# A change to a kernel

A Trainium2 kernel in raw Bass. Each change is traced through the code before it is run; then its result is given, and at the end why.

## The inputs

From the reference program:

~~~python
kernel_name = 'mk_vit_tower_d2_tok_img768_r4_dcd939'
~~~

The reference program's inputs, by name, type and shape:

~~~text
x: float32 [8, 3, 128, 128]
L0_tok_W: float32 [192, 768]
L0_tok_b: float32 [192]
L0_attn_w_inp: float32 [1, 192, 576]
L0_attn_b_inp: float32 [576]
L0_attn_w_out: float32 [1, 192, 192]
L0_attn_b_out: float32 [192]
L0_attn_omega: float32 [16, 16]
L0_ffn_Wg: float32 [192, 4]
L0_ffn_bg: float32 [4]
L0_ffn_Wge: float32 [4, 192, 8]
L0_ffn_bge: float32 [4, 8]
L0_ffn_W1: float32 [32, 192, 768]
L0_ffn_b1: float32 [32, 768]
L0_ffn_W2: float32 [32, 768, 192]
L0_ffn_b2: float32 [32, 192]
L1_attn_Wq: float32 [192, 192]
L1_attn_bq: float32 [192]
L1_attn_Wk: float32 [192, 192]
L1_attn_bk: float32 [192]
L1_attn_Wv: float32 [192, 192]
L1_attn_bv: float32 [192]
L1_attn_Wo: float32 [192, 192]
L1_attn_bo: float32 [192]
L1_ffn_gate_weight: float32 [8, 192]
L1_ffn_gate_bias: float32 [8]
L1_ffn_w1: float32 [8, 128, 192]
L1_ffn_w2: float32 [8, 192, 128]
L1_ffn_w3: float32 [8, 128, 192]
L1_ffn_sw1: float32 [128, 192]
L1_ffn_sw2: float32 [192, 128]
L1_ffn_sw3: float32 [128, 192]
~~~

## The kernel

This version passes the check below. Parts that the changes do not touch are left out, as marked.

~~~python
import math
from contextlib import ExitStack, nullcontext
import numpy as np
import concourse.bass as bass
from concourse import mybir
F32 = mybir.dt.float32
I32 = mybir.dt.int32
U32 = mybir.dt.uint32
F16 = mybir.dt.float16
ALU = mybir.AluOpType
ACT = mybir.ActivationFunctionType
X = mybir.AxisListType.X
P = 128
NIMG, NCH, IMG, PATCH = 8, 3, 128, 16
SIDE = IMG // PATCH
SEQ = SIDE * SIDE
TOK = NIMG * SEQ
NT = TOK // P
IPT = P // SEQ
D = 192
# ... lines 21 to 23 left out
H, HD = 12, 16
HPAD = 32
# ... lines 26 to 31 left out
G, EG = 4, 8
NE = G * EG
HID = 768
KH = HID // P
PICKS = 4
NOV = (TOK * PICKS) // P - 1
XW = D + DB
RING = 4
STEPS = 8
ROUNDS = NE // STEPS
OV_ROUNDS = -(-NOV // STEPS)
# ... lines 43 to 57 left out
def shape_constants():
    c = np.zeros((P, NCONST), np.float32)
    def put(name, a):
        c[:, CONST[name][0]:CONST[name][1]] = a
    row = np.arange(P)
    pos = row % SEQ
    put("ident", np.eye(P))
    put("causal", np.arange(SEQ)[None, :] >= pos[:, None])
    put("future", -BIG * (np.arange(SEQ)[None, :] > pos[:, None]))
    half = D // 2
    freq = (1.0 / (np.float32(10000.0) ** (np.arange(half, dtype=np.float32) * np.float32(2.0) / np.float32(D)))).astype(np.float32)
    ang = pos.astype(np.float32)[:, None] * freq[None, :]
    put("rope_cos", np.repeat(np.cos(ang), 2, axis=1))
    put("rope_sin", np.stack([-np.sin(ang), np.sin(ang)], axis=2).reshape(P, D))
    put("before", row[:, None] < row[None, :])
    put("earlier", EG - np.arange(EG)[None, :])
    put("place", 1 + np.arange(P)[None, :])
    put("ones", 1.0)
# ... lines 76 to 82 stand in the diff
    put("rfm_eps", RFM_EPS)
    return c
def columns(w, twice=False):
    out = np.zeros((P, 2, w.shape[1]), np.float32)
# ... lines 87 to 90 left out
def rows_of(v):
    return np.broadcast_to(v[None, :], (P, v.shape[0]))
def by_parity(v):
    return np.repeat(v.reshape(NPAIR, 2, HD).transpose(1, 0, 2).reshape(2, D // 2), SEQ, axis=0)
def packed(*parts):
    return np.ascontiguousarray(np.concatenate([np.asarray(a, np.float32).reshape(a.shape[0], -1) for a in parts], axis=1))
# ... lines 97 to 127 left out
def vit_tower(nc, dram, consts, out, dbg=None):
    es = ExitStack()
    with es:
        def sb(name, shape, dt=F32):
            return es.enter_context(nc.sbuf_tensor(name, shape, dt))
        def sem(name):
            return es.enter_context(nc.semaphore(name))
        xn_rows = nc.dram_tensor("xn_rows", (TOK, XW), F32).ap()
        y_picks = nc.dram_tensor("y_picks", (PICKS * TOK, D), F32).ap()
# ... lines 137 to 145 left out
        def views(tile, *shapes):
            out, at = [], 0
            for shape in shapes:
                n = math.prod(shape)
                v = tile[:, at:at + n]
                out.append(v.rearrange("p (a b) -> p a b", a=shape[0]) if len(shape) == 2 else v)
                at += n
# ... lines 153 to 159 left out
        wqkT0, wv0, wo0 = views(attn0_w, (3, D + 1), (2, D), (2, D))
        wqkv1, wo1, bqk1, bv1, bo1 = views(attn1_in, (2, 3 * D), (2, D), (2 * D,), (D // 2,), (D,))
        wroute, broute, b1T, gate_wT, gate_b = views(route_in, (2, G + NE), (G + NE,), (KH, NE + OVPAD), (2, E1), (E1,))
        b1_rows, b2_rows = expert_rows[:, 0:HID], expert_rows[:, HID:HID + D]
# ... lines 164 to 169 stand in the diff
        mv = sb("mv", [P, NT, 2])
        rstd = sb("rstd", [P, NT, 1])
        xn = sb("xn", [P, NT, XW])
        xnT = sb("xnT", [P, 2, TOK])
        qk_pad = sb("qk_pad", [P, NT, 2 * H, HPAD])
        qk_padT = sb("qk_padT", [P, NT, 2 * HB, P])
        foff = sb("foff", [P, NT, 2 * H])
        fmax = sb("fmax", [P, NT, 1])
        fexp = sb("fexp", [P, NT, 2 * H, HD])
        turned = sb("turned", [P, NT, 2 * D])
# ... lines 180 to 185 stand in the diff
        att = sb("att", [P, NT, XW])
        attT = sb("attT", [P, NT, 2, P])
        ggl, gel = sb("ggl", [P, NT, G]), sb("gel", [P, NT * G, EG])
        work_g, work_e = sb("work_g", [P, NT, G]), sb("work_e", [P, NT * G, EG])
# ... lines 190 to 194 left out
        gates = sb("gates", [P, 2, NT * (1 + G)])
        gate_sum = sb("gate_sum", [P, NT * (1 + G)])
        group_gate = sb("group_gate", [P, 2, NT, G])
        comb = sb("comb", [P, NT, NE])
        combT = sb("combT", [NE, TOK])
# ... lines 200 to 211 left out
        pick_g, pick_e = sb("pick_g", [P, 2, NT, G]), sb("pick_e", [P, 2, NT, NE])
        pick_gates = sb("pick_gates", [P, PICKS, NT, G])
        pick_w = sb("pick_w", [P, PICKS * NT])
# ... lines 215 to 223 left out
        y_back = qk_padT[:, :, :, :].rearrange("p t j n -> p t (j n)").rearrange("p t (k d) -> p t k d", k=PICKS)
        score, biased = sb("score", [P, NT, E1]), sb("biased", [P, NT, E1])
        group_sum, shut = sb("group_sum", [P, NT, G]), sb("shut", [P, NT, G])
        chosen_1 = [pick_e[:, r, 0, :].rearrange("p (t e) -> p t e", t=NT) for r in range(2)]
        score_sum, cw = sb("score_sum", [P, NT]), sb("cw", [P, NT, E1])
        rope_swap = after_probs.rearrange("p (t n) -> p t n", t=NT)
        silu = after_probs[:, 0:2 * TOK].rearrange("p (b n) -> p b n", b=2)
        gated = after_probs[:, 2 * TOK:4 * TOK].rearrange("p (b n) -> p b n", b=2)
        ps = es.enter_context(nc.psum_tensor("ps", [P, 8, BANK], F32))
        x_in_dma = [sem(f"x_in_dma{t}") for t in range(NT)]
# ... lines 234 to 239 stand in the diff
        omega_step, omega_sb = sem("omega_step"), sem("omega_sb")
        w_feat_mm, w_feat_sb = sem("w_feat_mm"), sem("w_feat_sb")
        v_mm, v_sb = sem("v_mm"), sem("v_sb")
        qk_mm, feat_centred, qk_pad_ready = sem("qk_mm"), sem("feat_centred"), sem("qk_pad_ready")
        rope_sum = sem("rope_sum")
        qk_padT_mm, qk_padT_sb = sem("qk_padT_mm"), sem("qk_padT_sb")
        scores_mm, scores_read, centred, probs_exp = sem("scores_mm"), sem("scores_read"), sem("centred"), sem("probs_exp")
        probsT_mm, probsT_sb = sem("probsT_mm"), sem("probsT_sb")
        att_mm, att_ready, attT_mm, attT_sb, proj_mm = sem("att_mm"), sem("att_ready"), sem("attT_mm"), sem("attT_sb"), sem("proj_mm")
        route_dma, xn_dma = sem("route_dma"), sem("xn_dma")
        logits_mm, chosen_ready, counts_mm, count_col_mm = sem("logits_mm"), sem("chosen_ready"), sem("counts_mm"), sem("count_col_mm")
        tables_ready, onehot_ready, ids_mm, ids_sb = sem("tables_ready"), sem("onehot_ready"), sem("ids_mm"), sem("ids_sb")
        pool_may = sem("pool_may")
        gates_centred, gates_exp, comb_ready = sem("gates_centred"), sem("gates_exp"), sem("comb_ready")
# ... lines 254 to 260 stand in the diff
        y_back_dma = [sem(f"y_back_dma{t}") for t in range(NT)]
        ffn_dma = sem("ffn_dma")
        qk_biased, rope_cos_part = sem("qk_biased"), sem("rope_cos_part")
        gate_mm, score_ready = sem("gate_mm"), sem("score_ready")
        up1_mm, silu_done, gated_ready, down1_mm, summed = sem("up1_mm"), sem("silu_done"), sem("gated_ready"), sem("down1_mm"), sem("summed")
        dve_step = sem("dve_step")
        out_dma = sem("out_dma")
        ident = const("ident")
        def number_of_ov_tiles(engine):
            engine.wait_ge(tile_info_ready, TILE_INFO)
            return engine.value_load(ov_tiles[0:1, 0:1], min_val=0, max_val=NOV)
        def where_tile(engine, tiles, ov_round, step):
            if ov_round is None or (isinstance(ov_round, int) and ov_round * STEPS + step < 0):
                return nullcontext()
            return engine.If(tiles > ov_round * STEPS + step)
        def is_overflow(ov_round, step):
            return ov_round is not None and not (isinstance(ov_round, int) and ov_round * STEPS + step < 0)
        def expert_of(engine, i, ov_round, step):
            if not is_overflow(ov_round, step):
                return i * STEPS + step
            return engine.value_load(tile_expert[0:1, bass.ds(ov_round * STEPS + step, 1)], min_val=0, max_val=NE - 1)
        def rounds(engine, body):
            body(0, None, True, None)
            with engine.Fori(1, ROUNDS - 1) as i:
# ... lines 285 to 294 stand in the diff
        def _(sp):
            for t in range(NT):
                sp.dma_start(patchesT[:, t].rearrange("p k n -> p (k n)"), dram["patches"][:, t * KP * P:(t + 1) * KP * P]).then_inc(x_in_dma[t], 16)
            sp.dma_start(attn0_rows[:, :], dram["attn0_rows"]).then_inc(attn0_rows_dma, 16)
            sp.dma_start(attn0_w[:, :], dram["attn0_w"]).then_inc(attn0_dma, 16)
            sp.dma_start(attn1_in[:, :], dram["attn1_in"]).then_inc(attn1_dma, 16)
            sp.dma_start(route_in[:, :], dram["route_in"]).then_inc(route_dma, 16)
            sp.dma_start(expert_rows[:, :], dram["expert_rows"]).then_inc(route_dma, 16)
            def load_expert(e, u, done):
                sp.dma_start(expert_w[:, u, :], dram["experts"][bass.ds(e, 1), :, :].rearrange("a p n -> (a p) n")).then_inc(done, 16)
            for u in range(RING):
                load_expert(u, u, w_dma[u])
            sp.dma_start(ffn1[:, :], dram["ffn1_in"]).then_inc(ffn_dma, 16)
            sp.wait_ge(xn_ready, 2 * NT)
            sp.dma_start(xn_rows.rearrange("(t p) d -> p t d", p=P), xn[:, :, :]).then_inc(xn_dma, 16)
            def feed(i, ov_round, first, tiles):
                for u in range(STEPS):
                    with where_tile(sp, tiles, ov_round, u):
                        with where_tile(sp, tiles, ov_round, u + RING):
                            sp.wait_ge(down_mm, i * STEPS + u + 1)
                            load_expert(expert_of(sp, i, ov_round, u + RING), u % RING, w_dma[u % RING])
# ... lines 316 to 324 stand in the diff
        @block.gpsimd
        def _(pool):
            pool.memset(qk_pad[:, :, :, HD:HPAD], 0.0).then_inc(pads_zeroed, 1)
# ... lines 328 to 338 left out
            pool.tensor_copy(row_codes[:, :, :, 0], const("token").unsqueeze(2).to_broadcast([P, NT, NE])).then_inc(tables_ready, 1)
            pool.wait_ge(attn0_rows_dma, 16)
            for a in range(2):
# ... lines 342 to 346 left out
                for t in range(NT):
                    pool.wait_ge(h_ready, h_round * NT + t + 1)
                    pool.tensor_tensor(hb[:, t], h[:, t], bo[a][:, :], ALU.add).then_inc(hb_ready, 1)
                if a == 0:
                    def gather(i, u, first=False):
# ... lines 352 to 356 left out
                        pool.indirect_dma_start(out=x_rows[:, x_u, :], out_offset=None, in_=xn_rows,
                                                in_offset=bass.IndirectOffsetOnAxis(ap=row_ids[:, u % STEPS, 0:1], axis=0),
                                                bounds_check=TOK - 1, oob_is_err=False).then_inc(x_dma[x_u], 16)
                    def send(i, ov_round, first, tiles):
                        for u in range(STEPS):
                            with where_tile(pool, tiles, ov_round, u):
                                with where_tile(pool, tiles, ov_round, u + IDS_AHEAD):
                                    gather(i, u + IDS_AHEAD)
                                pool.wait_ge(y_ready, i * STEPS + u + 1)
                                pool.sem_inc(pool_may, 1)
                                pool.indirect_dma_start(out=y_picks, out_offset=bass.IndirectOffsetOnAxis(ap=row_ids[:, u, 1:2], axis=0),
                                                        in_=y_rows[:, u % RING, :], in_offset=None,
                                                        bounds_check=PICKS * TOK - 1, oob_is_err=False).then_inc(y_dma[u % RING], 16)
# ... lines 370 to 374 left out
                else:
                    for t in range(NT):
                        pool.wait_ge(qk_biased, t + 1)
                        pool.tensor_tensor(fexp[:, t].rearrange("p h f -> p (h f)").rearrange("p (m n) -> p m n", m=2),
                                           turned[:, t].rearrange("p (m n) -> p m n", m=2),
                                           const("rope_cos").unsqueeze(1).to_broadcast([P, 2, D]), ALU.mult).then_inc(rope_cos_part, 1)
        @block.scalar
        def _(act):
# ... lines 383 to 385 left out
            def turned_tokens(r):
                act.wait_ge(moments, (r + 1) * NT)
                act.activation(rstd[:, :, 0], mv[:, :, 1], ACT.Sqrt, bias=const("ln_eps")).then_inc(deviation, 1)
                for t in range(NT):
                    act.wait_ge(xnT_mm, r * NT + t + 1)
                    act.copy(xnT[:, :, t * P:(t + 1) * P], ps[:, TOKENS_BANK[r > 0][t], 0:2 * P].rearrange("p (c n) -> p c n", c=2)).then_inc(xnT_sb, 1)
            act.wait_ge(w_feat_mm, 1)
            for c, rows in ((0, slice(0, P)), (1, slice(0, DB + 1))):
                w = ps[rows, 4 + c, 0:3 * (P + P // HD)].rearrange("p (b n) -> p b n", b=3)
                act.copy(w_feat[rows, c, 0:2 * D].rearrange("p (b n) -> p b n", b=3), w[:, :, 0:P]).then_inc(w_feat_sb, 1)
                act.copy(w_feat[rows, c, 2 * D:].rearrange("p (b n) -> p b n", b=3), w[:, :, P:]).then_inc(w_feat_sb, 1)
# ... lines 397 to 400 left out
            def features_turned(t):
                act.wait_ge(qk_padT_mm, t + 1)
                bank = TURN_BANK[0][t]
# ... lines 404 to 412 left out
            def attention_out(a):
                for t in range(NT):
                    act.wait_ge(attT_mm, NT * a + t + 1)
                    act.copy(attT[:, t], ps[:, 2 * t + 1, 0:2 * P].rearrange("p (c n) -> p c n", c=2)).then_inc(attT_sb, 1)
# ... lines 417 to 427 left out
            def attention(a):
                for t in range(NT):
                    act.wait_ge(qk_padT_mm, NT * a + t + 1)
                    bank = TURN_BANK[a][t]
                    act.copy(qk_padT[:, t].rearrange("p (b j) n -> p b (j n)", b=2), ps[:, bank:bank + 2, 0:HB * P]).then_inc(qk_padT_sb, 1)
                for t in range(NT):
                    act.wait_ge(centred, t + 1)
                    act.activation(probs[:, t].rearrange("p h k -> p (h k)"), probs[:, t].rearrange("p h k -> p (h k)"),
                                   ACT.Exp, scale=float(HD) ** -0.5).then_inc(probs_exp, 1)
                for t in range(NT):
                    act.wait_ge(probsT_mm, t + 1)
                    act.copy(probsT[:, t].rearrange("p (b j) n -> p b (j n)", b=2), ps[:, 2 * t:2 * t + 2, 0:NPAIR // 2 * P]).then_inc(probsT_sb, 1)
# ... lines 440 to 443 left out
            act.activation(gates[:, 1, :], gates[:, 1, :], ACT.Exp).then_inc(gates_exp, 1)
            def gelus(i, ov_round, first, tiles):
                for u in range(STEPS):
                    tile = i * STEPS + u
                    if first and u == 1:
                        act.wait_ge(ov_mm, 1)
                        act.copy(b1T[:, :, NE:NE + NOV], ps[:, 7, 256:256 + KH * NOV].rearrange("p (c e) -> p c e", c=KH)).then_inc(b1T_sb, 1)
                        act.copy(tile_expert[0:1, 0:NOV], ps[0:1, 7, 384:384 + NOV]).then_inc(tile_info_ready, 1)
                    with where_tile(act, tiles, ov_round, u):
                        act.wait_ge(up_mm, tile + 1)
                        for c in range(KH):
# ... lines 455 to 463 stand in the diff
            act.wait_ge(gate_mm, 1)
            act.activation(score[:, :, :].rearrange("p (t b) e -> p b t e", b=2), ps[:, 4:8:2, 0:NT // 2 * E1].rearrange("p b (t e) -> p b t e", e=E1),
                           ACT.Sigmoid).then_inc(score_ready, 1)
            def silus(n, u, first=False):
                act.wait_ge(up1_mm, n + 1)
                if not first:
# ... lines 470 to 473 left out
            silus(2, 0)
            with act.Fori(1, N1 // 2) as i:
                silus(2 * i + 1, 1)
# ... lines 477 to 482 stand in the diff
                for k in range(KP):
                    last = nc.tensor.matmul(ps[:, t, 0:D], patchesT[:, t, k, :], wtokT[:, k, :],
                                            start=(k == 0), stop=(k == KP - 1))
# ... lines 486 to 488 left out
            for c, cols in ((0, slice(0, P)), (1, slice(P, D + 1))):
                for b in range(3):
                    last = nc.tensor.matmul(ps[0:cols.stop - cols.start, 4 + c, b * (P + P // HD):(b + 1) * (P + P // HD)],
                                            wqkT0[:, b, cols], omega_bd[:, :], start=True, stop=True)
            last.then_inc(w_feat_mm, 1)
            def turn_tokens(r):
                for t in range(NT):
                    pe.wait_ge(xn_ready, r * NT + t + 1)
                    for c in range(2):
                        last = nc.tensor.transpose(ps[:, TOKENS_BANK[r > 0][t], c * P:(c + 1) * P], xn[:, t, c * P:(c + 1) * P], ident)
# ... lines 499 to 539 left out
            def scores_by_key(t):
                for j in range(HB):
                    for b in range(IPT):
                        for i in range(HG):
                            rows, cols, half = slice(i * HPAD, i * HPAD + HD), slice(b * SEQ, (b + 1) * SEQ), slice(i % 2 * SEQ, (i % 2 + 1) * SEQ)
# ... lines 545 to 547 left out
            def attention_0():
# ... lines 549 to 573 left out
                for t in range(NT):
                    pe.wait_ge(scores_read, t + 1)
                    for b in range(IPT):
                        for g in range(2):
                            for j in range(HB):
                                pair = 2 * j + g
# ... lines 580 to 583 left out
            def attention(a):
                for t in range(NT):
                    pe.wait_ge(qk_pad_ready, NT * a + t + 1)
                    if TURN_BANK[a][t] in TURN_BANK[a][:t]:
                        pe.wait_ge(qk_padT_sb, NT * a + TURN_BANK[a].index(TURN_BANK[a][t]) + 1)
# ... lines 589 to 591 left out
                for t in range(NT):
# ... lines 593 to 599 left out
                    for i in range(HG):
                        for j in range(HB):
                            for b in range(IPT):
                                rows, cols = slice(i * HPAD, i * HPAD + HD), slice(b * SEQ, (b + 1) * SEQ)
# ... lines 604 to 639 left out
            nc.tensor.matmul(seen[:, 0:NT], const("before"), chosen[:, :, :], start=True, stop=False)
# ... lines 641 to 648 left out
            def ids_in(i, step, ov_round=None):
                tile, b = i * STEPS + step, step % 2
# ... lines 651 to 656 left out
                last.then_inc(ids_mm, 1)
            def rows_in(i, u):
                b, x_u = u % 2, u % RING
                pe.wait_ge(x_dma[x_u], 16 * (i * (STEPS // RING) + u // RING + 1))
                for c in range(2):
                    last = nc.tensor.transpose(ps[:, b, c * P:(c + 1) * P], x_rows[:, x_u, c * P:(c + 1) * P], ident)
                last.then_inc(rowsT_mm, 1)
            def up_in(i, u):
                buf, w_u = u % 2, u % RING
                pe.wait_ge(w_dma[w_u], 16 * (i * (STEPS // RING) + u // RING + 1))
                pe.wait_ge(rowsT_sb, i * STEPS + u + 1)
                for half in range(2):
                    for c in range(KH // 2):
                        nc.tensor.matmul(ps[:, 2 + 2 * buf + half, c * P:(c + 1) * P], w1[:, w_u, (c + 3 * half) * P:(c + 3 * half + 1) * P],
                                         x_rowsT[:, buf, 0, :], start=(c == 0), stop=False, skip_group_check=True)
                for c in range(KH // 2):
                    for half in range(2):
                        rows = slice(half * DB, (half + 1) * DB)
                        last = nc.tensor.matmul(ps[:, 2 + 2 * buf + half, c * P:(c + 1) * P], w1_tail[rows, w_u, c * P:(c + 1) * P],
                                                x_rowsT[rows, buf, 1, :], start=False, stop=True, skip_group_check=True)
                last.then_inc(up_mm, 1)
            def experts(i, ov_round, first, tiles):
                for u in range(STEPS):
                    with where_tile(pe, tiles, ov_round, u):
                        with where_tile(pe, tiles, ov_round, u + 1):
                            up_in(i, u + 1)
                        with where_tile(pe, tiles, ov_round, u + IDS_AHEAD):
                            ids_in(i, u + IDS_AHEAD, ov_round)
                        with where_tile(pe, tiles, ov_round, u + 2):
                            rows_in(i, u + 2)
                        if first and u == 0:
                            pe.wait_ge(ov_onehot_ready, 1)
                            for c in range(KH):
                                nc.tensor.matmul(ps[:, 7, 256 + c * NOV:256 + (c + 1) * NOV], b1_rows[:, c * P:(c + 1) * P], ov_onehot[:, :], start=True, stop=True)
                            nc.tensor.matmul(ps[0:1, 7, 384:384 + NOV], const("row", NE), ov_onehot[:, :], start=True, stop=True).then_inc(ov_mm, 1)
# ... lines 692 to 697 stand in the diff
                        for c in range(KH):
                            last = nc.tensor.matmul(ps[:, 6 + u % 2, 0:D], hidden[:, u % 2, c, :], w2[:, u % RING, c, :], start=(c == 0), stop=(c == KH - 1))
                        last.then_inc(down_mm, 1)
# ... lines 701 to 706 left out
            rows_in(0, 1)
            up_in(0, 0)
            pe.wait_ge(extra_col_ready, 1)
# ... lines 710 to 724 stand in the diff
                for t in (pair, pair + 1):
                    pe.wait_ge(xnT_sb, 2 * NT + (NT if t == 3 else t + 1))
                    nc.tensor.matmul(ps[:, t, 0:2 * D], xnT[:, 0, t * P:(t + 1) * P], wqkv1[:, 0, 0:2 * D], start=True, stop=False)
                for t in (pair, pair + 1):
# ... lines 729 to 774 left out
        def _(dve):
            steps = [0]
            def step(ins):
                steps[0] += 1
                ins.then_inc(dve_step, 1)
                return steps[0]
            def after(n):
                dve.wait_ge(dve_step, n)
            def layer_norm(r):
                dve.wait_ge(deviation, r + 1)
                after(step(dve.reciprocal(rstd[:, :, 0], rstd[:, :, 0])))
                for t in range(NT):
                    ins = dve.tensor_scalar(xn[:, t, 0:D], h[:, t], mv[:, t, 0:1], rstd[:, t], ALU.subtract, ALU.mult)
                    if r == 0:
                        ins.then_inc(xn_ready, 1)
                        continue
                    dve.tensor_scalar(xn[:, t, D:XW], h[:, t, DA:D], mv[:, t, 0:1], rstd[:, t], ALU.subtract, ALU.mult).then_inc(xn_ready, 1)
            def token_moments(r, t):
                dve.wait_ge(h_ready, r * NT + t + 1)
                after(step(dve.bn_stats(stats[:, t], h[:, t])))
                dve.bn_aggr(mv[:, t], stats[:, t]).then_inc(moments, 1)
            def values_out(a):
                for g in range(2):
                    dve.wait_ge(v_mm, 2 * a + g + 1)
                    for q in range(2):
                        rows = slice(q * SEQ, (q + 1) * SEQ)
                        dve.tensor_tensor(v_bd[rows, 4 * g:4 * g + 4, :, q * VW:q * VW + HD],
                                          ps[rows, 6 + g, 0:2 * D].rearrange("p (b j d) -> p b j d", b=4, d=HD),
                                          bv1[rows, :].rearrange("p (j d) -> p j d", d=HD).unsqueeze(1).to_broadcast([SEQ, 4, NPAIR, HD]),
                                          ALU.add).then_inc(v_sb, 1)
            def attention(a):
                for t in range(NT):
# ... lines 807 to 809 left out
                    mask = const("future").unsqueeze(1).unsqueeze(1).to_broadcast([P, HG, HB, SEQ])
                    dve.tensor_tensor(dst, src, mask, ALU.add).then_inc(scores_read, 1)
                    dve.wait_ge(scores_read, NT * a + t + 1)
                    after(step(dve.tensor_reduce(rowmax[:, t], probs[:, t], X, ALU.max)))
                    dve.tensor_tensor(probs[:, t], probs[:, t], rowmax[:, t].unsqueeze(2).to_broadcast([P, H, SEQ]), ALU.subtract).then_inc(centred, 1)
                attention_out(a)
            def attention_out(a):
                for t in range(NT):
                    dve.wait_ge(att_mm, NT * a + t + 1)
                    o = ps[:, 2 * t, 0:H * VW].rearrange("p (h c) -> p h c", c=VW)
                    if a == 0:
                        after(step(dve.tensor_scalar(rden[:, t], o[:, :, HD], RFM_EPS * HD, None, ALU.add)))
# ... lines 822 to 824 left out
                    dve.tensor_tensor(att[:, t, 0:D].rearrange("p (h c) -> p h c", c=HD), o[:, :, 0:HD],
                                      rden[:, t].unsqueeze(2).to_broadcast([P, H, HD]), ALU.mult).then_inc(att_ready, 1)
                for t in range(NT):
                    dve.wait_ge(proj_mm, NT * a + t + 1)
# ... lines 829 to 834 stand in the diff
            dve.wait_ge(omega_sb, 1)
            dve.tensor_reduce(omega_bd[:, P:], omega_bd[:, 0:P].rearrange("p (h f) -> p h f", f=HD), X, ALU.add).then_inc(omega_step, 1)
            dve.wait_ge(omega_step, 1)
            dve.tensor_scalar(omega_bd[:, P:], omega_bd[:, P:], 0.5, None, ALU.mult).then_inc(omega_sb, 1)
            for t in range(NT):
                dve.wait_ge(embed_mm, t + 1)
                dve.tensor_tensor(h[:, t], ps[:, t, 0:D], btok, ALU.add).then_inc(h_ready, 1)
                token_moments(0, t)
            layer_norm(0)
            for t in range(NT):
# ... lines 845 to 848 left out
                step(dve.tensor_tensor(foff[:, t, 0:H], foff[:, t, 0:H], half_sum[:, 0:H], ALU.add))
                after(step(dve.tensor_scalar(foff[:, t, H:2 * H], half_sum[:, H:2 * H], fmax[:, t], None, ALU.add)))
                dve.tensor_tensor(turned[:, t].rearrange("p (h f) -> p h f", f=HD), s,
                                  foff[:, t].unsqueeze(2).to_broadcast([P, 2 * H, HD]), ALU.subtract).then_inc(feat_centred, 1)
            for t in range(NT):
                dve.wait_ge(scores_mm, t + 1)
                dve.tensor_tensor(probsT[:, t].rearrange("p (g j) (b q) -> p g (j b) q", g=2, b=IPT),
                                  ps[:, 2 * t:2 * t + 2, 0:HB * IPT * SEQ].rearrange("p g (m q) -> p g m q", q=SEQ),
                                  const("causal").unsqueeze(1).unsqueeze(1).to_broadcast([P, 2, HB * IPT, SEQ]), ALU.mult).then_inc(scores_read, 1)
# ... lines 858 to 865 left out
            def top2(jobs):
                def each(ins):
                    after([step(ins(*job)) for job in jobs][-1])
                for r in range(2):
# ... lines 870 to 873 left out
                    each(lambda v, hot, work, rest, best, at, n: dve.tensor_tensor(
                        work, work, const("earlier")[:, EG - n:EG].unsqueeze(1).to_broadcast(list(work.shape)), ALU.mult))
                    each(lambda v, hot, work, rest, best, at, n: dve.tensor_reduce(at, work, X, ALU.max))
                    each(lambda v, hot, work, rest, best, at, n: dve.tensor_tensor(
                        hot[r], work, at.unsqueeze(2).to_broadcast(list(work.shape)), ALU.is_equal))
                    if r == 0:
                        each(lambda v, hot, work, rest, best, at, n: dve.scalar_tensor_tensor(
                            out=rest, in0=hot[0], scalar=-BIG, in1=v, op0=ALU.mult, op1=ALU.add))
            def group_job(values):
                return (values, [pick_g[:, r] for r in range(2)], work_g[:, :, :], rest_g[:, :, :],
                        [best[:, r, 0:NT] for r in range(2)], first_of[:, 0:NT], G)
            by_group = "p t (g e) -> p (t g) e"
            hot_e = [pick_e[:, r].rearrange(by_group, g=G) for r in range(2)]
            top2([group_job(ggl[:, :, :]),
                  (gel[:, :, :], hot_e, work_e[:, :, :], rest_e[:, :, :], [best[:, r, NT:] for r in range(2)], first_of[:, NT:], EG)])
            step(dve.tensor_tensor(sel_g[:, :, :], pick_g[:, 0], pick_g[:, 1], ALU.add))
            after(step(dve.tensor_tensor(sel_e[:, :, :], hot_e[0], hot_e[1], ALU.add)))
            def by_expert(x):
                return x.rearrange("p t g -> p (t g)").unsqueeze(2).to_broadcast([P, NT * G, EG])
            dve.tensor_tensor(chosen[:, :, :].rearrange(by_group, g=G), sel_e[:, :, :], by_expert(sel_g[:, :, :]), ALU.mult).then_inc(chosen_ready, 1)
# ... lines 894 to 902 stand in the diff
            after(step(dve.scalar_tensor_tensor(out=home_place[:, :, :], in0=place, scalar=1.0, in1=chosen[:, :, :], op0=ALU.add, op1=ALU.mult)))
            after(codes_done)
            def mark(i, step_, ov_round=None):
                tile, b = i * STEPS + step_, step_ % 2
                if not (isinstance(tile, int) and tile < 2):
                    dve.wait_ge(ids_mm, tile - 1)
                where = place16[:, :].unsqueeze(1).to_broadcast([P, NT, P])
                one = bass.ds(expert_of(dve, i, ov_round, step_), 1)
                if is_overflow(ov_round, step_):
                    ins = dve.scalar_tensor_tensor(out=onehot[:, b], in0=ov_place[:, :, one].to_broadcast([P, NT, P]),
                                                   scalar=const("ov_first")[:, bass.ds(ov_round * STEPS + step_, 1)], in1=where, op0=ALU.subtract, op1=ALU.is_equal)
                else:
                    ins = dve.tensor_tensor(onehot[:, b], home_place[:, :, one].to_broadcast([P, NT, P]), where, ALU.is_equal)
                ins.then_inc(onehot_ready, 1)
            def ids_out(i, step_, first=False):
                tile = i * STEPS + step_
                dve.wait_ge(ids_mm, tile + 1)
                if not (first and step_ < STEPS):
                    dve.wait_ge(y_dma[step_ % RING], 16 * (i * (STEPS // RING) + step_ // RING - 1))
                dve.tensor_tensor(row_ids[:, step_ % STEPS, :], ps[:, step_ % 2, 2 * P:2 * P + 2], const("no_row"), ALU.add).then_inc(ids_sb, 1)
# ... lines 923 to 929 left out
            def extra_tiles(dst, src):
                after(step(dve.tensor_scalar(dst, src, float(P), None, ALU.is_gt)))
                for m in range(2, NT):
                    ins = dve.scalar_tensor_tensor(out=dst, in0=src, scalar=float(m * P), in1=dst, op0=ALU.is_gt, op1=ALU.add)
# ... lines 934 to 948 left out
            step(dve.tensor_tensor(extra_end[:, :], extra_at[:, :], extra_col[:, :], ALU.add))
            after(step(dve.tensor_scalar(ov_from[:, :], const("index", NE), extra_at[:, 0:1], None, ALU.is_ge)))
            dve.scalar_tensor_tensor(out=ov_onehot[:, :], in0=const("index", NE), scalar=extra_end[:, 0:1], in1=ov_from[:, :],
                                     op0=ALU.is_lt, op1=ALU.mult).then_inc(ov_onehot_ready, 1)
            def ov_places():
                after(step(dve.tensor_scalar(ov_shift[:, :], extra_sum[:, 0:NE], float(P), float(P), ALU.mult, ALU.subtract)))
                after(step(dve.tensor_tensor(ov_place[:, :, :], home_place[:, :, :], ov_shift[:, :].unsqueeze(1).to_broadcast([P, NT, NE]), ALU.add)))
                after(step(dve.tensor_tensor(ov_place[:, :, :], ov_place[:, :, :], chosen[:, :, :], ALU.mult)))
            def pick_weights():
                dve.wait_ge(gates_exp, 1)
                after(step(dve.tensor_scalar(gate_sum[:, :], gates[:, 1, :], 1.0, None, ALU.add)))
                after(step(dve.reciprocal(gates[:, 0, :], gate_sum[:, :])))
                after(step(dve.tensor_tensor(gates[:, 1, :], gates[:, 1, :], gates[:, 0, :], ALU.mult)))
                after(step(dve.tensor_tensor(pick_gates[:, :, :, :].rearrange("p (a b) t g -> p a b (t g)", a=2),
                                             pick_g[:, :, :, :].rearrange("p a t g -> p a (t g)").unsqueeze(2).to_broadcast([P, 2, 2, NT * G]),
# ... lines 964 to 970 stand in the diff
                work = [work_e[:, :, :], rest_e[:, :, :]]
                for r in range(2):
                    n = step(dve.tensor_tensor(work[r], hot_e[r], gates[:, r, NT:].unsqueeze(2).to_broadcast([P, NT * G, EG]), ALU.mult))
                after(n)
                step(dve.tensor_tensor(group_gate[:, 0], group_gate[:, 0], group_gate[:, 1], ALU.add))
                after(step(dve.tensor_tensor(work[0], work[0], work[1], ALU.add)))
                dve.tensor_tensor(comb[:, :, :].rearrange(by_group, g=G), work[0], by_expert(group_gate[:, 0]), ALU.mult).then_inc(comb_ready, 1)
            def results(i, ov_round, first, tiles):
                for u in range(STEPS):
                    with where_tile(dve, tiles, ov_round, u):
                        with where_tile(dve, tiles, ov_round, u + HOT_AHEAD):
                            mark(i, u + HOT_AHEAD, ov_round)
                        with where_tile(dve, tiles, ov_round, u + 2):
                            dve.wait_ge(rowsT_mm, i * STEPS + u + 3)
                            with where_tile(dve, tiles, ov_round, u + IDS_AHEAD):
                                ids_out(i, u + IDS_AHEAD, first)
# ... lines 987 to 1018 stand in the diff
                s2 = rope_swap[:, t, 0:2 * D].rearrange("p (m n r) -> p m n r", m=2, r=2)
                sin = const("rope_sin").rearrange("p (n r) -> p n r", r=2)
                dve.wait_ge(qk_biased, t + 1)
                for r in range(2):
                    n = step(dve.tensor_tensor(s2[:, :, :, r], x2[:, :, :, 1 - r], sin[:, :, r].unsqueeze(1).to_broadcast([P, 2, D // 2]), ALU.mult))
                after(n)
                dve.wait_ge(rope_cos_part, t + 1)
                dve.tensor_tensor(qk_pad[:, t, :, 0:HD], fexp[:, t], rope_swap[:, t, 0:2 * D].rearrange("p (h f) -> p h f", f=HD), ALU.add).then_inc(qk_pad_ready, 1)
            for t in range(NT):
                dve.wait_ge(qk_mm, NT + t + 1)
                dve.tensor_tensor(turned[:, t], ps[:, t, 0:2 * D], bqk1[:, :], ALU.add).then_inc(qk_biased, 1)
# ... lines 1030 to 1050 left out
            def gate_product(n, u, first=False):
# ... lines 1052 to 1054 left out
                dve.tensor_tensor(gated[:, u, :], silu[:, u, :], ps[:, 2 * u + 1, :], ALU.mult).then_inc(gated_ready, 1)
            def add_expert(n, u):
                dve.wait_ge(down1_mm, n + 1)
                dve.wait_ge(summed, n)
                for t in range(NT):
                    ins = dve.scalar_tensor_tensor(out=h[:, t], in0=ps[:, 6 - 2 * u + t // 2, (t % 2) * D:(t % 2 + 1) * D],
                                                   scalar=cw[:, t, bass.ds(n - 1, 1)], in1=h[:, t], op0=ALU.mult, op1=ALU.add)
                ins.then_inc(summed, 1)
# ... lines 1063 to 1065 left out
            dve.wait_ge(h_ready, LAST_H * NT)
            for g in range(2):
                hg = h[:, 2 * g:2 * g + 2, :]
                ins = dve.tensor_tensor(hg, ps[:, 6 + g, 0:2 * D].rearrange("p (t d) -> p t d", t=2), hg, ALU.add)
            ins.then_inc(summed, 1)
            gate_product(2, 0)
            add_expert(1, 1)
            with dve.Fori(1, N1 // 2) as i:
                gate_product(2 * i + 1, 1)
                add_expert(2 * i, 0)
                gate_product(2 * i + 2, 0)
# ... lines 1077 to 1082 stand in the diff
LAST_H = 4
def kernel(**inputs):
    import concourse.bacc as bacc
    from concourse.bass_utils import run_bass_kernel_spmd
    nc = bacc.Bacc("TRN2", target_bir_lowering=False, num_devices=1)
    arrays = {f"in_{name}": a for name, a in laid_out({n: np.asarray(v) for n, v in inputs.items()}).items()}
# ... lines 1089 to 1094 left out
~~~

## The check

Each version is built for the chip and then run in the instruction-level simulator with its race detector on. The run must end, and the outputs must be finite and agree with the reference within bounds. A version can fail by a data race, a semaphore race, a deadlock, NaN or inf, wrong values, a read of memory that it has not written, or a refusal by the build. The simulator fills memory that was never written with NaN and refuses most reads of bytes that still belong to an earlier tile.

## Change 1, to the kernel above

~~~diff
--- before.py
+++ after.py
@@ -76,7 +76,7 @@
     put("index", np.arange(NOV)[None, :])
     put("row", row[:, None])
     put("token", row[:, None] + P * np.arange(NT)[None, :] - TOK)
-    put("y_row", row[:, None] + P * np.arange(NT)[None, :] - PICKS * TOK)
+    put("y_row", PICKS * (row[:, None] + P * np.arange(NT)[None, :] - TOK))
     put("no_row", np.array([TOK, PICKS * TOK])[None, :])
     put("ov_first", P * np.arange(OVPAD)[None, :])
     put("ln_eps", LN_EPS)
@@ -164,6 +164,7 @@
         wo, bo = [wo0, wo1], [bo0, bo1]
         omega_bd = sb("omega_bd", [P, P + P // HD])
         w_feat = sb("w_feat", [P, 2, 2 * D + 2 * H])
+        filler = sb("filler", [P, 2 * P])
         h = sb("h", [P, NT, D])
         hb = sb("hb", [P, NT, D])
         stats = sb("stats", [P, NT, 6])
@@ -180,6 +181,7 @@
         probs = sb("probs", [P, NT, H, SEQ])
         probsT = sb("probsT", [P, NT, NPAIR, P])
         patchesT = probsT[:, :, :, :].rearrange("p t j n -> p t (j n)").rearrange("p t (k n) -> p t k n", k=KP)
+        pick_diag = probsT[:, :, :, :].rearrange("p t j n -> p (t j) n")[:, 0:PICKS * NT, :].rearrange("p (k t) n -> p k t n", k=PICKS)
         rowmax = sb("rowmax", [P, NT, H])
         v_bd = sb("v_bd", [P, NIMG, NPAIR, 2 * VW])
         rden = sb("rden", [P, NT, H])
@@ -234,6 +236,7 @@
         wtok_dma, const_dma, attn0_rows_dma, attn0_dma, attn1_dma = sem("wtok_dma"), sem("const_dma"), sem("attn0_rows_dma"), sem("attn0_dma"), sem("attn1_dma")
         pads_zeroed, rows_zeroed = sem("pads_zeroed"), sem("rows_zeroed")
         embed_mm = sem("embed_mm")
+        filler_ready = sem("filler_ready")
         h_ready, hb_ready = sem("h_ready"), sem("hb_ready")
         moments, deviation = sem("moments"), sem("deviation")
         xn_ready, xnT_mm, xnT_sb = sem("xn_ready"), sem("xnT_mm"), sem("xnT_sb")
@@ -254,7 +257,8 @@
         extra_col_ready, extra_at_mm, ov_onehot_ready, ov_mm, tile_info_ready = (
             sem("extra_col_ready"), sem("extra_at_mm"), sem("ov_onehot_ready"), sem("ov_mm"), sem("tile_info_ready"))
         b1T_sb = sem("b1T_sb")
-        combT_mm, combT_sb, b2_mm, b2_added = sem("combT_mm"), sem("combT_sb"), sem("b2_mm"), sem("b2_added")
+        combT_mm, combT_sb = sem("combT_mm"), sem("combT_sb")
+        pick_diag_ready, picks_mm = sem("pick_diag_ready"), sem("picks_mm")
         w_dma, x_dma, y_dma = ([sem(f"{n}{u}") for u in range(RING)] for n in ("w_dma", "x_dma", "y_dma"))
         rowsT_mm, rowsT_sb, up_mm, gelu_done, down_mm, y_ready = (
             sem("rowsT_mm"), sem("rowsT_sb"), sem("up_mm"), sem("gelu_done"), sem("down_mm"), sem("y_ready"))
@@ -285,10 +289,11 @@
                 body(i, None, False, None)
             tiles = number_of_ov_tiles(engine)
             body(ROUNDS - 1, -1, False, tiles)
-            with engine.Fori(0, OV_ROUNDS) as r:
-                with engine.If(tiles > r * STEPS):
-                    body(r + ROUNDS, r, False, tiles)
-                engine.nop()
+            with engine.If(tiles > 0):
+                with engine.Fori(0, OV_ROUNDS) as r:
+                    with engine.If(tiles > r * STEPS):
+                        body(r + ROUNDS, r, False, tiles)
+                    engine.nop()
             return tiles
         block = es.enter_context(nc.Block())
         @block.sync
@@ -316,9 +321,9 @@
             tiles = rounds(sp, feed)
             for u in range(RING):
                 sp.wait_ge(y_dma[u], 16 * ((tiles + (NE + RING - 1 - u)) // RING))
-            y_tok = y_picks[0:PICKS * TOK, :].rearrange("(k t p) d -> t p k d", k=PICKS, p=P)
-            for t in range(NT):
-                sp.dma_start(y_back[:, t], y_tok[t]).then_inc(y_back_dma[t], 16)
+            y_tok = y_picks.rearrange("(t p k) d -> t p (k d)", p=P, k=PICKS)
+            for t in range(NT):
+                sp.dma_start(y_back[:, t].rearrange("p k d -> p (k d)"), y_tok[t]).then_inc(y_back_dma[t], 16)
             sp.wait_ge(summed, N1)
             sp.dma_start(out.rearrange("(t i) s d -> (i s) t d", t=NT), h[:, :, :]).then_inc(out_dma, 16)
             sp.wait_ge(out_dma, 16)
@@ -455,9 +460,10 @@
                             last = act.activation(hidden[:, u % 2, c, :], ps[:, 2 + 2 * (u % 2) + c // 3, (c % 3) * P:(c % 3 + 1) * P], ACT.Gelu,
                                                   bias=b1T[:, c, bass.ds(tile, 1)])
                         last.then_inc(gelu_done, 1)
+                    if first and u == COMB_STEP:
+                        act.wait_ge(combT_mm, 1)
+                        act.copy(combT[:, :].rearrange("e (b n) -> e b n", b=2), ps[0:NE, 6:8, 2 * P:4 * P]).then_inc(combT_sb, 1)
             rounds(act, gelus)
-            act.wait_ge(combT_mm, 1)
-            act.copy(combT[:, :], ps[0:NE, 0, 0:TOK]).then_inc(combT_sb, 1)
             turned_tokens(2)
             attention(1)
             turned_tokens(3)
@@ -477,6 +483,10 @@
                 silus(2 * i + 2, 0)
         @block.tensor
         def _(pe):
+            def keep_busy(n, bank, cols=2 * P):
+                for _ in range(n):
+                    nc.tensor.matmul(ps[:, bank, 0:cols], filler[:, 0:P], filler[:, 0:cols], start=True, stop=True)
+            pe.wait_ge(filler_ready, 1)
             pe.wait_ge(wtok_dma, 16)
             for t in range(NT):
                 pe.wait_ge(x_in_dma[t], 16)
@@ -692,6 +702,11 @@
                         if first and u == 1:
                             pe.wait_ge(tile_info_ready, TILE_INFO)
                             pe.wait_ge(b1T_sb, 1)
+                        if first and u == COMB_STEP:
+                            pe.wait_ge(comb_ready, 1)
+                            for t in range(NT):
+                                last = nc.tensor.transpose(ps[0:NE, 6 + t // 2, (2 + t % 2) * P:(3 + t % 2) * P], comb[:, t, :], ident)
+                            last.then_inc(combT_mm, 1)
                         pe.wait_ge(gelu_done, i * STEPS + u + 1)
                         if not (first and u < 2):
                             pe.wait_ge(y_ready, i * STEPS + u - 1)
@@ -710,15 +725,16 @@
             nc.tensor.matmul(ps[0:NE, 6, 1:2], const("before", NE, NE), extra_col[:, :], start=True, stop=True).then_inc(extra_at_mm, 1)
             tiles = rounds(pe, experts)
             pe.wait_ge(y_ready, tiles + NE)
-            pe.wait_ge(comb_ready, 1)
-            for t in range(NT):
-                last = nc.tensor.transpose(ps[0:NE, 0, t * P:(t + 1) * P], comb[:, t, :], ident)
-            last.then_inc(combT_mm, 1)
             pe.wait_ge(combT_sb, 1)
             for t in range(NT):
-                last = nc.tensor.matmul(ps[:, 2 + t // 2, (t % 2) * D:(t % 2 + 1) * D], combT[:, t * P:(t + 1) * P], b2_rows[:, :], start=True, stop=True)
-            last.then_inc(b2_mm, 1)
-            pe.wait_ge(b2_added, 2)
+                nc.tensor.matmul(ps[:, 2 * t, 0:D], combT[:, t * P:(t + 1) * P], b2_rows[:, :], start=True, stop=False)
+            keep_busy(4, 7)
+            pe.wait_ge(pick_diag_ready, NT)
+            for t in range(NT):
+                pe.wait_ge(y_back_dma[t], 16)
+                for k in range(PICKS):
+                    last = nc.tensor.matmul(ps[:, 2 * t, 0:D], pick_diag[:, k, t, :], y_back[:, t, k, :], start=False, stop=(k == PICKS - 1))
+                last.then_inc(picks_mm, 1)
             turn_tokens(2)
             pe.wait_ge(attn1_dma, 16)
             for pair in range(0, NT, 2):
@@ -829,6 +845,7 @@
                     dve.wait_ge(hb_ready, NT * a + t + 1)
                     dve.tensor_tensor(h[:, t], ps[:, 2 * t, 0:D], hb[:, t], ALU.add).then_inc(h_ready, 1)
                     token_moments(2 * a + 1, t)
+            dve.memset(filler[:, :], 0.0).then_inc(filler_ready, 1)
             dve.wait_ge(const_dma, 16)
             dve.wait_ge(attn0_rows_dma, 16)
             dve.tensor_scalar(omega_bd[:, 0:P], omega_raw, float(HD) ** -0.25, None, ALU.mult).then_inc(omega_sb, 1)
@@ -894,9 +911,9 @@
             dve.tensor_tensor(gates[:, 1, :], best[:, 1, :], best[:, 0, :], ALU.subtract).then_inc(gates_centred, 1)
             dve.wait_ge(tables_ready, 2)
             codes = row_codes[:, :, :, 1].rearrange(by_group, g=G)
-            after(step(dve.scalar_tensor_tensor(out=work_e[:, :, :].rearrange("p (t g) e -> p t (g e)", t=NT), in0=pick_e[:, 1], scalar=float(TOK),
+            after(step(dve.scalar_tensor_tensor(out=work_e[:, :, :].rearrange("p (t g) e -> p t (g e)", t=NT), in0=pick_e[:, 1], scalar=1.0,
                                                 in1=const("y_row").unsqueeze(2).to_broadcast([P, NT, NE]), op0=ALU.mult, op1=ALU.add)))
-            codes_done = step(dve.scalar_tensor_tensor(out=codes, in0=by_expert(pick_g[:, 1]), scalar=float(2 * TOK), in1=work_e[:, :, :], op0=ALU.mult, op1=ALU.add))
+            codes_done = step(dve.scalar_tensor_tensor(out=codes, in0=by_expert(pick_g[:, 1]), scalar=2.0, in1=work_e[:, :, :], op0=ALU.mult, op1=ALU.add))
             step(dve.memset(extra[:, 0:1], 0.0))
             dve.wait_ge(counts_mm, 1)
             count, place = ps[:, 7, NT * NE:(NT + 1) * NE], ps[:, 7, 0:NT * NE].rearrange("p (t e) -> p t e", t=NT)
@@ -964,7 +981,12 @@
                                              gates[:, :, NT:].unsqueeze(1).to_broadcast([P, 2, 2, NT * G]), ALU.mult)))
                 after(step(dve.tensor_reduce(pick_w[:, :], pick_gates[:, :, :, :].rearrange("p k t g -> p (k t) g"), X, ALU.add)))
                 w = pick_w[:, :].rearrange("p (a b t) -> p a b t", a=2, b=2)
-                step(dve.tensor_tensor(w, w, gates[:, :, 0:NT].unsqueeze(2).to_broadcast([P, 2, 2, NT]), ALU.mult))
+                weighted.append(step(dve.tensor_tensor(w, w, gates[:, :, 0:NT].unsqueeze(2).to_broadcast([P, 2, 2, NT]), ALU.mult)))
+            weighted = []
+            def pick_diagonals(k):
+                after(weighted[0])
+                dve.tensor_tensor(pick_diag[:, k], ident.unsqueeze(1).to_broadcast([P, NT, P]),
+                                  pick_w[:, k * NT:(k + 1) * NT].unsqueeze(2).to_broadcast([P, NT, P]), ALU.mult).then_inc(pick_diag_ready, 1)
             def combine_weights():
                 for r in range(2):
                     step(dve.tensor_tensor(group_gate[:, r], pick_g[:, r], gates[:, r, 0:NT].unsqueeze(2).to_broadcast([P, NT, G]), ALU.mult))
@@ -987,32 +1009,17 @@
                             rows_out(u)
                         if first and u < 3:
                             (pick_weights, combine_weights, ov_places)[u]()
+                        if first and 3 <= u < 3 + PICKS:
+                            pick_diagonals(u - 3)
                         dve.wait_ge(down_mm, i * STEPS + u + 1)
                         if not (first and u < RING):
                             dve.wait_ge(y_dma[u % RING], 16 * (i * (STEPS // RING) + u // RING))
                         dve.tensor_copy(y_rows[:, u % RING, :], ps[:, 6 + u % 2, 0:D]).then_inc(y_ready, 1)
             rounds(dve, results)
-            dve.wait_ge(b2_mm, 1)
-            for g in range(2):
-                dve.tensor_tensor(hb[:, 2 * g:2 * g + 2, :], ps[:, 2 + g, 0:2 * D].rearrange("p (t d) -> p t d", t=2),
-                                  h[:, 2 * g:2 * g + 2, :], ALU.add).then_inc(b2_added, 1)
-            dve.wait_ge(b2_added, 2)
-            after(steps[0])
-            for pair in range(0, NT, 2):
-                dve.wait_ge(y_back_dma[pair], 16)
-                dve.wait_ge(y_back_dma[pair + 1], 16)
-                for k in range(PICKS):
-                    for t in (pair, pair + 1):
-                        ins = dve.scalar_tensor_tensor(out=(h if k == PICKS - 1 else hb)[:, t], in0=y_back[:, t, k],
-                                                       scalar=pick_w[:, k * NT + t:k * NT + t + 1], in1=hb[:, t], op0=ALU.mult, op1=ALU.add)
-                        if k == PICKS - 1:
-                            ins.then_inc(h_ready, 1)
-                        else:
-                            n = step(ins)
-                    if k < PICKS - 1:
-                        after(n)
-                for t in (pair, pair + 1):
-                    token_moments(2, t)
+            for t in range(NT):
+                dve.wait_ge(picks_mm, t + 1)
+                dve.tensor_tensor(h[:, t], ps[:, 2 * t, 0:D], h[:, t], ALU.add).then_inc(h_ready, 1)
+                token_moments(2, t)
             layer_norm(2)
             def rotate(t):
                 x2 = turned[:, t].rearrange("p (m n r) -> p m n r", m=2, r=2)
@@ -1077,6 +1084,7 @@
                 add_expert(2 * i + 1, 1)
             add_expert(N1 - 1, 0)
 TILE_INFO = 2
+COMB_STEP = 3
 PADS = 7
 TURN_BANK = ((4, 6, 4, 6), (4, 0, 2, 4))
 TOKENS_BANK = ((4, 5, 6, 7), (1, 3, 5, 7))
~~~

### Trace

**Step 1. Hunks.**
1. `y_row` becomes token-major: 4·(token − 512).
2. New SBUF `filler` [128, 256].
3. `pick_diag` is a view on `probsT` slabs 0..15, [p, k, t, n].
4. Semaphore `filler_ready`.
5. `b2_mm` and `b2_added` go; `pick_diag_ready` and `picks_mm` come.
6. The overflow `Fori` is wrapped in `If(tiles > 0)`.
7. SP reads `y_picks` as (t p k) into `y_back`.
8. ACT copies `combT` from banks 6:8, columns 256..511, at first round u = 3.
9. PE: `keep_busy`, wait on `filler_ready`.
10. PE transposes `comb` into banks 6 and 7 at first round u = 3.
11. PE after the rounds: b2 and pick matmuls into banks 0, 2, 4, 6; filler into bank 7; the `b2_added` wait goes.
12. DVE memsets `filler`.
13. Code scalars become 1.0 and 2.0.
14. `weighted`, `pick_diagonals`.
15. DVE calls `pick_diagonals` at u = 3..6; the tail becomes one add per tile.
16. `COMB_STEP = 3`.

**Step 2. Row codes (1, 7, 13).** TOK = 512, NT = 4, PICKS = 4. Code = 4·(tok − 512) + pick_e[1] + 2·pick_g[1]; `no_row` adds 2048, giving 4·tok + k with k = 2a + b. Token 0 gives rows 0..3, token 511 gives 2044..2047, within `bounds_check` 2047. The read `(t p k) d` maps row (t·128 + p)·4 + k, the same index. `pick_w` is `(a b t)`, so slice `k*NT:(k+1)*NT` is pick k. The layouts agree.

**Step 3. `filler` and hunk 6.** The memset is DVE's first instruction and PE waits `filler_ready >= 1`, so the only reader is ordered. 1 KiB per partition is small growth. With tiles = 0 the inner `If` never ran a body, so no semaphore count changes.

**Step 4. `pick_diag` over `probsT`.** NPAIR·HD = 96 gives NPAIR = 6, so 24 slabs exist and 16 are used. Layer-0 PE reads of `probsT` precede `proj_mm`, which DVE waited on in `attention_out` long before. DVE writes all 16 slabs; `pick_diag_ready` reaches 4 = NT = PICKS, and PE waits for 4. `weighted` is filled at u = 0, before u = 3. ACT's layer-1 write of `probsT` waits `probsT_mm`, incremented by PE instructions issued after the pick matmuls; the Trainium skill, TensorE page, states that matmuls complete in program order. That chain closes the overwrite.

**Step 5. Transposes at u = 3 against DVE reads of banks 6 and 7.** PE's first round:
- u = 1: down matmuls into bank 7, `down_mm` = 2.
- u = 2: `pe.wait_ge(y_ready, i * STEPS + u - 1)` waits for 1; down into bank 6, `down_mm` = 3.
- u = 3: `up_in(0, 4)`, `ids_in`, `rows_in(0, 5)`, then `wait_ge(comb_ready, 1)` and four transposes: t = 0, 1 into bank 6 columns 256..511, t = 2, 3 into bank 7 columns 256..511. The waits `gelu_done >= 4` and `y_ready >= 2` come only after them.

DVE at u = 2 runs `ov_places`, waits `down_mm >= 3`, then `tensor_copy(y_rows[:, 2, :], ps[:, 6, 0:D])`, raising `y_ready` to 3. Is that read of bank 6 ordered with the transposes?

PE's waits before them: `comb_ready` comes from `combine_weights` at DVE u = 1, before the u = 1 copy. `up_in(0, 4)` waits `rowsT_sb >= 5`. At DVE step u the wait is `rowsT_mm >= u + 3` followed by `rows_out(u)`, whose body is left out; by that count step 2 handles tile 4 and gives value 5, before the u = 2 copy. `ids_in`'s waits are left out; the printed `mark` of step 2 also precedes that copy, and a later mark depends on HOT_AHEAD − IDS_AHEAD, which is unprinted. `rows_in(0, 5)` waits `x_dma[1] >= 32`, from Pool gathers issued ahead, before `y_ready >= 3` is waited on. No printed wait places the transposes after the bank-6 copy; both merely follow `down_mm` = 3. The columns are disjoint (0..191 against 256..511), but partitions 0..31 are quadrant 0 of the same bank. The Trainium skill, PSUM page, states that two engines on one bank × quadrant collide even at disjoint columns. This is an unordered PE write against a DVE read in bank 6. Bank 7's u = 1 copy precedes DVE step 2 in program order and is the lesser worry.

**Step 6. ACT's `combT` copy against PE and DVE.** ACT at u = 3 issues six Gelus, the last with `then_inc(gelu_done, 1)` (value 4), then `wait_ge(combT_mm, 1)` and the copy from `ps[0:NE, 6:8, 2*P:4*P]`. PE at u = 3 waits `gelu_done >= 4` and `y_ready >= 2`, then writes `ps[:, 7, 0:D]` with six matmuls. Does PE wait for the copy? `combT_sb` is waited on only after `rounds(pe, experts)`. The increment that releases the bank-7 matmuls is the instruction just before ACT's copy, and `combT_mm` is already 1 because the transposes precede those matmuls on PE. So both start from the same event with nothing between them. DVE's u = 3 copy from bank 7 (`down_mm >= 4`) is likewise not ordered with ACT's read. The first link is `gelu_done >= 5`, which covers only the u = 4 matmuls. The bytes differ, so values would survive in a byte model, but the bank × quadrant 0 of bank 7 is shared by ACT and PE on every schedule without an order.

The passing code reads bank 7 from ACT too, at u == 1, and there PE guards it: `pe.wait_ge(tile_info_ready, TILE_INFO)` and `pe.wait_ge(b1T_sb, 1)` stand before the first bank-7 down matmul. The new block at u == 3 has no such wait. Those same waits do close the overwrite of `ov_mm`'s columns 256.. by the t = 2, 3 transposes.

**Step 7. Tail groups.** `y_ready >= tiles + NE` puts all DVE round work before PE's writes to banks 0, 2, 4, 6, 7. Each group has its own bank with `start=True` on the b2 matmul; `keep_busy` clears bits in bank 7 only. `y_back_dma[t] >= 16` guards each moving operand. DVE reads bank 2t after `picks_mm >= t + 1` while PE writes bank 2t + 2. The sum is b2 term plus weighted picks plus `h`, as before.

**Step 8. Removed waits.** `b2_added` guarded banks 2 and 3 before `turn_tokens(2)`. That now writes banks 1, 3, 5, 7 after `xn_ready`, which follows all four adds through `moments` and `deviation`. `y_back` aliases `qk_padT`; ACT's rewrite waits `qk_padT_mm`, issued after the pick matmuls. `h_ready` still gains 4 here. `token_moments` waits `h_ready`, covering the same-engine read.

**Step 9. Weighing.** Indices, counts and values hold, and no wait cycle appears: `comb_ready` needs only `down_mm` = 1 and `gates_exp`. Unordered sharings of two PSUM banks are new in the first round at u = 3. The earlier is the transposes into bank 6 against DVE's u = 2 copy, partly subject to unprinted waits. The second, ACT's read of bank 7 against PE's down matmuls, stands on printed lines alone and holds on every schedule. The forecast is a data race as a PSUM bank conflict.

Verdict before the run: it fails with a data race (chance of passing: 10 in 100).

### Result

The version failed with a data race.

~~~text
PsumBankConflict: PSUM bank conflict (core 0): PE WRITE(ps) and the earlier DVE READ(ps) both use PSUM bank 6, partitions 0-31, and nothing orders them: the earlier instruction is DVE instruction #161 and engine PE is only synchronized with DVE instructions through #157.
Prior Instruction I-5734 : DVE TensorCopy wait:S[down_mm]>=3 out=[dt.float32@fexp_set+896:[[1536, 128], [1, 192]]] in=[dt.float32@ps_set+3072:[[4096, 128], [1, 192]]]  update:S[y_ready]++1
Current Instruction I-2914 :  PE Matmult wait:S[comb_ready]>=1 out=[dt.float32@ps_set+3328:[[4096, 32], [1, 128]]] in=[dt.float32@cst_set:[[1084, 128], [1, 128]], dt.float32@comb_set:[[128, 128], [1, 32]]] start_tensor_calc=True stop_tensor_calc=True is_transpose=True tile_size=(128, 32) tile_position=(0, 0) 
~~~

## Trying a fix

Step 5 found this: PE's transpose of `comb` into bank 6, partitions 0-31, has no order after DVE's `down_mm>=3` copy, #161; PE knows DVE only through #157. `y_ready` must reach 3 first. Step 6's bank-7 slip is the same kind: `combT_sb` must precede the step-3 down matmuls.

~~~diff
--- before.py
+++ after.py
@@ -705,7 +705,9 @@
                         if first and u == COMB_STEP:
                             pe.wait_ge(comb_ready, 1)
+                            pe.wait_ge(y_ready, COMB_STEP)
                             for t in range(NT):
                                 last = nc.tensor.transpose(ps[0:NE, 6 + t // 2, (2 + t % 2) * P:(3 + t % 2) * P], comb[:, t, :], ident)
                             last.then_inc(combT_mm, 1)
+                            pe.wait_ge(combT_sb, 1)
                         pe.wait_ge(gelu_done, i * STEPS + u + 1)
                         if not (first and u < 2):
~~~

`y_ready >= 3` puts the DVE copies from both banks before the transposes. `combT_sb >= 1` puts ACT's read before the down matmuls, and so before DVE's copy at u = 3. The new risk is deadlock: DVE's third copy needs `down_mm` = 3, already issued, and ACT's fourth Gelu needs `up_mm` = 4, raised at u = 2. No printed cycle appears. Left-out waits and a fault hidden in the new tail keep some doubt. Chance of passing: 85 in 100.

The patched version passed the check.

The run confirms that the pair of waits closes the reported bank 6 conflict, and no second fault or deadlock showed; the patched version was not run on a chip. It cures the fault and keeps the move to `COMB_STEP`. PE now waits there for DVE's third copy and for ACT's `combT` copy. The `combT_sb` wait was not run alone, so its need rests on the code; it makes the tail's `pe.wait_ge(combT_sb, 1)` redundant.

## Why change 1 failed

The rule comes from the Trainium skill, PSUM page: two engines that access one bank × 32-partition quadrant at the same time collide, even at disjoint columns.

Before the change, PE's loop writes to bank 6, from the first round's `u` = 2 on, stood behind `pe.wait_ge(y_ready, i * STEPS + u - 1)`, and the transposes of `comb` went to bank 0 after `y_ready >= tiles + NE`. When such accesses overlap, a chip raises `PSUM_COLLISION` and `y_rows` can be wrong.

The trace in hindsight. Step 5 decided it, naming the reported pair. It rested partly on left-out lines (`rows_out`, the waits of `ids_in`, the unprinted `IDS_AHEAD` and `HOT_AHEAD`). The message settles that doubt: PE's order with DVE ends four instructions before the copy.

Step 9 is false in "`comb_ready` needs only `down_mm` = 1 and `gates_exp`". DVE at `u` = 1 also waits `rowsT_mm >= 4` before `combine_weights`.

Step 9 leaned more on step 6's conflict of ACT and PE in bank 7. The run stopped at the bank 6 pair, so that conflict was never reported, and the patched version orders it with `combT_sb`.

To carry over. When a PE write moves into spare columns of a PSUM bank that a pipelined loop rotates through, find the last access, read or write, to that bank × quadrant by another engine and compare its semaphore count with the waits that stand before the new write, not after it. Disjoint columns give no protection. Then do the same for the read of the new data and the next write to the bank.
